# Adjacency penalties of the attention stage: the first edge type moved to a squared activation on the scalar engine, with a negated identity, a new constant and new semaphore accounting

A Trainium2 kernel in raw Bass, reviewed for correctness before it was run.

## The reference

~~~python
import numpy as np
import jax
import jax.numpy as jnp
def _softmax(x, axis=-1):
    return jax.nn.softmax(x, axis=axis)
def _gelu(x):
    return jax.nn.gelu(x, approximate=True)
def _silu(x):
    return jax.nn.silu(x)
def _sigmoid(x):
    return jax.nn.sigmoid(x)
def _layernorm(x, axis=-1, eps=1e-05):
    m = jnp.mean(x, axis=axis, keepdims=True)
    v = jnp.var(x, axis=axis, keepdims=True)
    return (x - m) / jnp.sqrt(v + eps)
def _scatter_add(tgt, idx, src, axis=0):
    return tgt.at[idx].add(src)
def _segment_sum(src, seg, n):
    return jax.ops.segment_sum(src, seg, n)
kernel_name = 'mk_adj_ffn_d1_adj_r2_1a37ab'
def setup_inputs(seed: int=0):
    np.random.seed(seed)
    _w = jnp.asarray
    def _rec_inputs():
        import jax
        import jax.numpy as jnp
        _gk = jax.random.key(seed)
        x = -0.0002422 + 1 * jax.random.normal(jax.random.fold_in(_gk, 1), (128, 128, 128), jnp.float32)
        _a = jax.random.bernoulli(jax.random.fold_in(_gk, 2), 0.125, (128, 128, 128))
        _a = jnp.logical_or(_a, jnp.swapaxes(_a, -1, -2))
        _a = jnp.logical_or(_a, jnp.eye(128, dtype=bool))
        adj = _a.astype(jnp.int32)
        return (x, adj)
    x, adj = _rec_inputs()
    def _L0_gnn_setup():
        import jax, jax.numpy as jnp
        import numpy as np
        NEG_INF = -9000000000000000.0
        LEAKY_SLOPE = 0.2
        key = jax.random.key(seed)
        k1, k2, k3, k4, k5, k6 = jax.random.split(key, 6)
        B, N, D = (256, 200, 128)
        hidden = jax.random.normal(k1, (B, N, D), dtype=jnp.float32)
        adj = jax.random.randint(k2, (B, N, N), 0, 5, dtype=jnp.int32)
        a0 = jax.random.normal(k3, (D,), dtype=jnp.float32)
        a1 = jax.random.normal(k4, (D,), dtype=jnp.float32)
        a2 = jax.random.normal(k5, (D,), dtype=jnp.float32)
        a3 = jax.random.normal(k6, (D,), dtype=jnp.float32)
        return {'hidden': hidden, 'adj': adj, 'a0': a0, 'a1': a1, 'a2': a2, 'a3': a3}
    _L0_gnn_all = _L0_gnn_setup()
    _L0_gnn_in = {k: v for k, v in _L0_gnn_all.items() if k in ('a0', 'a1', 'a2', 'a3')}
    del _L0_gnn_all
    def _L0_ffn_setup():
        import jax, jax.numpy as jnp
        import numpy as np
        D_MODEL = 128
        N_EXPERTS = 16
        HIDDEN = 256
        SCALE = 0.02
        key = jax.random.key(seed)
        ks = jax.random.split(key, 5)
        x = jax.random.normal(ks[0], (4, 4096, D_MODEL), dtype=jnp.float32)
        gate_w = jax.random.normal(ks[1], (D_MODEL, N_EXPERTS), dtype=jnp.float32) * SCALE
        gate_b = jnp.zeros((N_EXPERTS,), dtype=jnp.float32)
        w1 = jax.random.normal(ks[2], (N_EXPERTS, D_MODEL, HIDDEN), dtype=jnp.float32) * SCALE
        w2 = jax.random.normal(ks[3], (N_EXPERTS, D_MODEL, HIDDEN), dtype=jnp.float32) * SCALE
        w3 = jax.random.normal(ks[4], (N_EXPERTS, HIDDEN, D_MODEL), dtype=jnp.float32) * SCALE
        return {'x': x, 'gate_w': gate_w, 'gate_b': gate_b, 'w1': w1, 'w2': w2, 'w3': w3}
    _L0_ffn_all = _L0_ffn_setup()
    _L0_ffn_in = {k: v for k, v in _L0_ffn_all.items() if k in ('gate_w', 'gate_b', 'w1', 'w2', 'w3')}
    del _L0_ffn_all
    return {'x': x, 'adj': adj, 'L0_gnn_a0': _L0_gnn_in['a0'], 'L0_gnn_a1': _L0_gnn_in['a1'], 'L0_gnn_a2': _L0_gnn_in['a2'], 'L0_gnn_a3': _L0_gnn_in['a3'], 'L0_ffn_gate_w': _L0_ffn_in['gate_w'], 'L0_ffn_gate_b': _L0_ffn_in['gate_b'], 'L0_ffn_w1': _L0_ffn_in['w1'], 'L0_ffn_w2': _L0_ffn_in['w2'], 'L0_ffn_w3': _L0_ffn_in['w3']}
def reference(x, adj, L0_gnn_a0, L0_gnn_a1, L0_gnn_a2, L0_gnn_a3, L0_ffn_gate_w, L0_ffn_gate_b, L0_ffn_w1, L0_ffn_w2, L0_ffn_w3):
    import jax
    import jax.numpy as jnp
    def _L0_gnn_ref(hidden, adj, a0, a1, a2, a3):
        import jax, jax.numpy as jnp
        import numpy as np
        NEG_INF = -9000000000000000.0
        LEAKY_SLOPE = 0.2
        def edge_score(a):
            s = jnp.einsum('bid,bjd->bij', hidden * a, hidden)
            return jax.nn.leaky_relu(s, LEAKY_SLOPE)
        e0, e1, e2, e3 = (edge_score(a0), edge_score(a1), edge_score(a2), edge_score(a3))
        alpha = jnp.where(adj == 1, e0, NEG_INF)
        alpha = jnp.where(adj == 2, e1, alpha)
        alpha = jnp.where(adj == 3, e2, alpha)
        alpha = jnp.where(adj == 4, e3, alpha)
        alpha = jax.nn.softmax(alpha, axis=-1)
        return jnp.matmul(alpha, hidden)
    def _L0_ffn_ref(x, gate_w, gate_b, w1, w2, w3):
        import jax, jax.numpy as jnp
        import numpy as np
        D_MODEL = 128
        N_EXPERTS = 16
        HIDDEN = 256
        SCALE = 0.02
        n_experts = w1.shape[0]
        logits = jnp.einsum('bsd,de->bse', x, gate_w) + gate_b
        probs = jax.nn.softmax(logits, axis=-1)
        top_probs, top_idx = jax.lax.top_k(probs, 2)
        top_probs = top_probs / jnp.sum(top_probs, axis=-1, keepdims=True)
        dispatch = jnp.sum(jax.nn.one_hot(top_idx, n_experts, dtype=x.dtype) * top_probs[..., None], axis=-2)
        h1 = jnp.einsum('bsd,edh->bseh', x, w1)
        h2 = jnp.einsum('bsd,edh->bseh', x, w2)
        hidden = jax.nn.silu(h1) * h2
        expert_out = jnp.einsum('bseh,eho->bseo', hidden, w3)
        return jnp.einsum('bseo,bse->bso', expert_out, dispatch)
    x = x + _L0_gnn_ref(_layernorm(x, axis=-1), adj, L0_gnn_a0, L0_gnn_a1, L0_gnn_a2, L0_gnn_a3)
    x = x + _L0_ffn_ref(_layernorm(x, axis=-1), L0_ffn_gate_w, L0_ffn_gate_b, L0_ffn_w1, L0_ffn_w2, L0_ffn_w3)
    return x
_drawn_inputs = setup_inputs
def setup_inputs(seed=0):
    import zlib
    import numpy as np
    out = dict(_drawn_inputs(seed))
    spreads = {'L0_ffn_gate_b': (0.0, 0.8)}
    factors = {'L0_ffn_gate_w': 8.0, 'L0_ffn_w1': 8.0, 'L0_ffn_w2': 8.0, 'L0_ffn_w3': 8.0}
    for name, (base, spread) in spreads.items():
        noise = np.random.default_rng([zlib.crc32(name.encode()), seed]).standard_normal(out[name].shape)
        drawn = base * np.exp(spread * noise) if base else spread * noise
        out[name] = jnp.asarray(drawn.astype(out[name].dtype))
    for name, factor in factors.items():
        out[name] = (out[name] * factor).astype(out[name].dtype)
    return out
~~~

## The kernel before

This version passed the check below.

Parts that the change does not touch are left out, as marked.

~~~python
import concourse.bass as bass
from concourse import mybir
from contextlib import ExitStack
import math
def gnn_then_moe(nc: bass.Bass, x, adj, a0, a1, a2, a3, gate_w, gate_b, w1, w2, w3, out):
    f32, bf16, i32, u32, u16 = (mybir.dt.float32, mybir.dt.bfloat16, mybir.dt.int32, mybir.dt.uint32,
                                mybir.dt.uint16)
    ALU, ACT, AX = mybir.AluOpType, mybir.ActivationFunctionType, mybir.AxisListType.X
    ds = bass.ds
    P = 128
    B, N, D = x.shape
    E, _, H = w1.shape
    K = 4
    T = 4
    G = B // T
    C = T * D
    TOP = 2
    EPS = 1e-5
    SLOPE = 0.2
    NEG_INF = -9e15
    TOKENS = B * N
    HC = H // P
    ROW = D + 6
    ROW2 = ROW + D
    RSTD, SHIFT, G0, SLOT1, G1, DEST = range(D, ROW)
    GATE = [G0, G1]
    W2 = 2 * P
    EW = 2 * H + HC * D
    UNIT = 1024
    AREA = 18 * UNIT
    IDLE = AREA - 3 * W2
    ROWS = E // 2 * AREA
    UP = 2 * H
    S = 12
    SURE = (TOKENS - E * (W2 - 1)) // W2
    PAIRS = TOKENS // W2 - SURE
    TILES = SURE + E // 2 + PAIRS
    TURNS_EACH = TILES // S
    BITS = 18
    MARK = 1 << BITS
    NOWHERE = 1 << 26
    EARLY = G - 6
    EARLY_TURNS = (EARLY * T * P - E * (W2 - 1)) // W2 // S
    LAST = 5
    FREE = 3
    LISTS = 12
    PADS = LISTS + 5
# ... lines 48 to 54 left out
    TILE = wholes[:first] + spread(mixed[:-LAST], spread(lones, wholes[first:])) + mixed[-LAST:]
    COPIES = [sum({"whole": 1, "lone": 0, "mixed": 2}[TILE[i][0]] for i in range(j % S, j + 1, S))
              for j in range(TILES)]
    HB, SB, XQ = 4, 6, 6
    T2 = 2 * T
    first_list = nc.dram_tensor("first_list", (ROWS, ROW), f32, kind="Internal").ap()
    second_list = nc.dram_tensor("second_list", (ROWS, ROW2), f32, kind="Internal").ap()
    x_v = x.rearrange("b n d -> n b d")
    adj_v = adj.rearrange("b n m -> n b m")
    table_row = nc.dram_tensor("table_row", (P, TOP), i32, kind="Internal").ap()
    out_rows = out.rearrange("b n d -> (b n) d")
    ctx = ExitStack()
    with ctx:
        def sb(name, shape, dt=f32):
            return ctx.enter_context(nc.sbuf_tensor(name, shape, dt))
        def pb(name, shape, dt=f32):
            return ctx.enter_context(nc.psum_tensor(name, shape, dt))
        def sem(name):
            return ctx.enter_context(nc.semaphore(name))
        X = sb("X", [P, XQ, C])
        wts = sb("wts", [P, E * EW])
        ident = sb("ident", [P, P])
        late = sb("late", [P, S * 2 * UP])
        attn = late[:, FREE * 2 * UP:]
        hTa = attn[:, (2 * K + 6) * C:(3 * K + 6) * C].rearrange("p (k c) -> p k c", k=K), \
            attn[:, 0:K * C].rearrange("p (k c) -> p k c", k=K)
        score = attn[:, K * C:(K + 1) * C]
        prob = attn[:, (K + 1) * C:(K + 3) * C].rearrange("p (q c) -> p q c", q=2)
        adjt = attn[:, (K + 3) * C:(K + 5) * C].bitcast(i32).rearrange("p (q c) -> p q c", q=2)
        adjb = attn[:, (K + 5) * C:(K + 6) * C].bitcast(bf16)[:, 0:C]
        pen = attn[:, (K + 6) * C:(2 * K + 6) * C].bitcast(bf16).rearrange("p (q k c) -> p q k c", q=2, k=K)
        identb = sb("identb", [P, P], bf16)
        stats = sb("stats", [P, 2, 2, T, 3])
        veps = sb("veps", [P, 2, 2, T])
        norm = sb("norm", [P, 2, 2, T, 2])
        euler = sb("euler", [P, T2])
        minus_half = sb("minus_half", [P, 2, T])
        negmean = sb("negmean", [P, 2, T])
        h = sb("h", [P, HB, C])
        hT = sb("hT", [P, 2, C])
        acol = sb("acol", [P, K])
        probT = sb("probT", [P, C])
        negmax = sb("negmax", [P, 2, T])
        unused = sb("unused", [P, T])
        rowsum = sb("rowsum", [P, 2, T])
        rinv = sb("rinv", [P, 2, T])
        stage = sb("stage", [P, SB, T * ROW])
        x1T = sb("x1T", [P, C])
        mean = sb("mean", [P, P])
        gwc = sb("gwc", [P, E])
        scaled = sb("scaled", [P, T, E])
        gwt = sb("gwt", [P, E])
# ... lines 107 to 180 left out
        TURNS = 4
# ... lines 182 to 186 left out
        bank = [pb(f"bank{i}", [P, 512]) for i in range(4)]
        psS = pb("psS", [P, T, K * D])
        psT, psE, psO, psL = bank
        psG = [psS[:, 0, :], psS[:, 1, :]]
        psU = [psS[:, 2, :], psS[:, 3, :]]
        psX = [psT[:, 0:W2], psT[:, W2:2 * W2]]
        psY = [psO[:, 0:W2], psO[:, W2:2 * W2]]
        s_const = sem("s_const")
        s_const2 = sem("s_const2")
        s_base = sem("s_base")
        s_small = sem("s_small")
        s_x = [sem(f"s_xg{i}") for i in range(XQ)]
        s_adj = [sem(f"s_adj{i}") for i in range(2)]
        s_turn2 = sem("s_turn2")
        s_turn = sem("s_turn")
        s_w = sem("s_w")
        s_st1 = sem("s_st1")
        s_ve = sem("s_ve")
        s_rs = sem("s_rs")
        s_sh = sem("s_sh")
        s_neg = sem("s_neg")
        s_h = sem("s_h")
        s_hTp = sem("s_hTp")
        s_hT = sem("s_hT")
        s_hTa = sem("s_hTa")
        s_S = sem("s_S")
        s_adjb = sem("s_adjb")
        s_pen = sem("s_pen")
        s_sel = sem("s_sel")
        s_nm = sem("s_nm")
        s_leaky = sem("s_leaky")
        s_prob = sem("s_prob")
        s_probTp = sem("s_probTp")
        s_probT = sem("s_probT")
        s_O = sem("s_O")
        s_rinv = sem("s_rinv")
        s_x1 = sem("s_x1")
        s_st2 = sem("s_st2")
        s_x1Tp = sem("s_x1Tp")
        s_x1T = sem("s_x1T")
        s_wmean = sem("s_wmean")
        s_gwc = sem("s_gwc")
        s_scaled = sem("s_scaled")
        s_L = sem("s_L")
# ... lines 231 to 260 left out
        s_lone = sem("s_lone")
        s_par = sem("s_par")
        s_padded = [sem(f"s_padded{r}") for r in range(TOP)]
        s_in = [sem(f"s_in{i}") for i in range(S)]
        s_we = [sem(f"s_we{i}") for i in range(S)]
        s_xn = [sem(f"s_xn{i}") for i in range(TURNS)]
        s_xTp = [sem(f"s_xTp{i}") for i in range(TURNS)]
        s_xT = [sem(f"s_xT{i}") for i in range(TURNS)]
        s_G = [sem(f"s_G{i}") for i in range(TURNS)]
        s_U = [sem(f"s_U{i}") for i in range(TURNS)]
        s_silu = [sem(f"s_silu{i}") for i in range(TURNS)]
        s_hid = [sem(f"s_hid{i}") for i in range(TURNS)]
        s_Y = [sem(f"s_Y{i}") for i in range(TURNS)]
        s_y = [sem(f"s_y{i}") for i in range(TURNS)]
        s_z = [sem(f"s_z{i}") for i in range(S)]
        CONSTS = 11
        AT = 2 * T * E
        def stage_v(p):
            return stage[:, p, :].rearrange("p (t c) -> p t c", t=T)
        def stage_pair(j):
            return stage[:, ds(2 * j % SB, 2), :].rearrange("p a (t c) -> p (a t) c", t=T)
        def wait(eng, s, value):
            if not isinstance(value, int) or value > 0:
                eng.wait_ge(s, value)
        def wait_apart(eng, *waits):
            waits = [(s, v if isinstance(v, int) else eng.snap(v)) for s, v in waits]
            eng.wait_ge(s_const, CONSTS)
            for s, value in waits:
                wait(eng, s, value)
        LAST_LAG = 1
        def steps(body):
            for s in range(-1, G + LAST_LAG):
                body(s, lambda lag: 0 <= s - lag < G)
        def pair(s, lag):
            return (s - lag) // 2 if 0 < s - lag < G and (s - lag) % 2 else None
        def norms(s):
            return slice(0 if s + 1 < G else 1, 2 if 0 <= s - 4 < G else 1)
        def tiles(eng, body, ahead, r, turns=1, between=None):
            first, end = r * TILES, (r + 1) * TILES
            def fixed(j):
# ... lines 301 to 308 left out
                    body(n, u, lambda d: True)
            for j in range(last * S, end + 1):
                fixed(j)
        def wait_in(eng, n, u, d):
            wait(eng, s_in[(u + d) % S], (n + (u + d) // S + 1) * 32)
        def done(eng, sems, n, u, d):
            wait(eng, sems[(u + d) % TURNS], n * (S // TURNS) + (u + d) // TURNS + 1)
        block = ctx.enter_context(nc.Block())
        @block.sync
        def _(sp):
            def load_x(g):
                wait(sp, s_x1, g - XQ + 1)
                sp.dma_start(X[:, g % XQ, :].rearrange("p (t d) -> p t d", t=T),
                             x_v[:, ds(g * T, T), :]).then_inc(s_x[g % XQ], 16)
            def load_adj(g):
                wait(sp, s_adjb, g - 1)
                sp.dma_start(adjt[:, g % 2, :].rearrange("p (t d) -> p t d", t=T),
                             adj_v[:, ds(g * T, T), :]).then_inc(s_adj[g % 2], 16)
            def load_expert(e):
                sp.dma_start(wts[:, ds(e * EW, H)], w1[ds(e, 1), :, :].rearrange("e d h -> d (e h)")
                             ).then_inc(s_w, 16)
                sp.dma_start(wts[:, ds(e * EW + H, H)], w2[ds(e, 1), :, :].rearrange("e d h -> d (e h)")
                             ).then_inc(s_w, 16)
                sp.dma_start(wts[:, ds(e * EW + 2 * H, HC * D)].rearrange("p (c o) -> p c o", c=HC),
                             w3[ds(e, 1), :, :].rearrange("e (c p) o -> p (e c) o", p=P)).then_inc(s_w, 16)
            load_x(0)
            load_adj(0)
            load_x(1)
            for k, a in enumerate((a0, a1, a2, a3)):
                sp.dma_start(acol[:, k:k + 1], a.rearrange("(d o) -> d o", o=1)).then_inc(s_small, 16)
            sp.dma_start(gwt[:, :], gate_w).then_inc(s_small, 16)
# ... lines 340 to 366 left out
            LISTS = ((first_list, ROW), (second_list, ROW2))
# ... lines 368 to 421 left out
                sp.sem_inc(s_turn, 1)
            for j in range(S):
                load_tile(1, j)
            load_whole_turns(1, whole_word)
            sp.wait_ge(s_padded[1], (E + 1) * 16)
            for j in range(EARLY_TURNS * S, TILES):
                load_tile(1, j)
            for u in range(S):
                sp.wait_ge(s_z[u], 2 * TURNS_EACH * 32)
        @block.gpsimd
        def _(pool):
            nc.gpsimd.memset(ident[:, :], 0.0).then_inc(s_const2, 1)
            nc.gpsimd.memset(ones[:, :], 1.0).then_inc(s_const2, 1)
            nc.gpsimd.memset(minus_half[:, :, :], -0.5).then_inc(s_const, 1)
            nc.gpsimd.memset(before[:, :], 0.0).then_inc(s_const, 1)
            nc.gpsimd.memset(euler[:, :], math.e).then_inc(s_const, 1)
            nc.gpsimd.memset(zeroE[:, :], 0.0).then_inc(s_const, 1)
            nc.gpsimd.memset(padding[:, :, :], 0.0).then_inc(s_const2, 1)
            nc.gpsimd.iota(eiota[:, :], [[1, E]], base=0, channel_multiplier=0,
                           allow_small_or_imprecise_dtypes=True).then_inc(s_const, 1)
            nc.gpsimd.iota(tileno[:, :], [[0, 1]], base=0, channel_multiplier=1,
                           allow_small_or_imprecise_dtypes=True).then_inc(s_const, 1)
            nc.gpsimd.iota(entry[:, :], [[1, 3 * E]], base=0, channel_multiplier=0,
                           allow_small_or_imprecise_dtypes=True).then_inc(s_const2, 1)
            nc.gpsimd.iota(nine[:, :], [[9, E]], base=0, channel_multiplier=0,
                           allow_small_or_imprecise_dtypes=True).then_inc(s_const2, 1)
            nc.gpsimd.iota(odd[:, :], [[0, E // 2], [1, 2]], base=0, channel_multiplier=0,
                           allow_small_or_imprecise_dtypes=True).then_inc(s_const2, 1)
            nc.gpsimd.iota(dest[:, :], [[N, B]], base=0, channel_multiplier=1).then_inc(s_const, 1)
            nc.gpsimd.iota(parity_i[:, :], [[0, 1]], base=0, channel_multiplier=1).then_inc(s_par, 1)
            nc.gpsimd.memset(unit[:, :], 0.0).then_inc(s_const2, 1)
            pool.wait_ge(s_const2, 7)
            nc.gpsimd.memset(unit[0:1, :], float(UNIT)).then_inc(s_const, 1)
            nc.gpsimd.affine_select(out=ident[:, :], in_=ident[:, :], compare_op=ALU.not_equal, fill=1.0,
                                    base=0, pattern=[[-1, P]], channel_multiplier=1).then_inc(s_const, 1)
            nc.gpsimd.affine_select(out=lower[:, :], in_=ones[:, :], compare_op=ALU.is_gt, fill=0.0,
                                    base=0, pattern=[[1, P]], channel_multiplier=-1).then_inc(s_const, 1)
            nc.gpsimd.memset(padding[:, :, SLOT1:SLOT1 + 1].bitcast(i32), NOWHERE).then_inc(s_pad, 1)
            nc.gpsimd.memset(padding[:, :, DEST:DEST + 1].bitcast(i32), NOWHERE).then_inc(s_pad, 1)
            nc.gpsimd.memset(takensum[:, :], 0.0).then_inc(s_const, 1)
            def places_and_norms(g):
                wait(pool, s_scat[g % SB], g // SB * (T * 16))
                pool.wait_ge(s_sh, g + 6)
                nc.gpsimd.tensor_copy(stage_v(g % SB)[:, :, DEST].bitcast(i32), dest[:, ds(g * T, T)]
                                      ).then_inc(s_dest, 1)
                nc.gpsimd.tensor_copy(stage_v(g % SB)[:, :, RSTD:SHIFT + 1], norm[:, g % 2, 1, :, :]
                                      ).then_inc(s_dest, 1)
            def norms_of(s):
                ln, b = norms(s), s % 2
                wait(pool, s_st1, min(s + 2, G))
                wait(pool, s_st2, s - 3)
                nc.gpsimd.tensor_scalar(veps[:, b, ln, :], stats[:, b, ln, :, 2], 1.0 / D, EPS, ALU.mult, ALU.add
                                        ).then_inc(s_ve, 1)
                wait(pool, s_sh, s + 1)
                nc.gpsimd.tensor_scalar(negmean[:, ln, :], stats[:, b, ln, :, 1], -1.0, None, ALU.mult
                                        ).then_inc(s_neg, 1)
                pool.wait_ge(s_ve, s + 2)
                wait(pool, s_h, min(s, G))
                wait(pool, s_scaled, s - 5)
                wait(pool, s_dest, 2 * (s - 6) + 2)
                nc.gpsimd.tensor_tensor(norm[:, b, ln, :, 0], veps[:, b, ln, :], minus_half[:, ln, :],
                                        ALU.pow).then_inc(s_rs, 1)
                pool.wait_ge(s_rs, s + 2)
                pool.wait_ge(s_neg, s + 2)
                nc.gpsimd.tensor_tensor(norm[:, b, ln, :, 1], negmean[:, ln, :], norm[:, b, ln, :, 0], ALU.mult
                                        ).then_inc(s_sh, 1)
            def second_gate(j):
                grp = stage_pair(j)
                pool.wait_ge(s_g1, j + 1)
                nc.gpsimd.tensor_tensor(grp[:, :, G1], e2[:, j % 2, :], grp[:, :, G0], ALU.mult).then_inc(s_g2, 1)
            def send(g):
                pool.wait_ge(s_dest, 2 * g + 2)
                pool.wait_ge(s_slot, g // 2 + 1)
                pool.wait_ge(s_g2, g // 2 + 1)
                for t in range(T):
                    pool.indirect_dma_start(
                        first_list[:, :], bass.IndirectOffsetOnAxis(ap=slot[:, g % SB, t:t + 1], axis=0),
                        stage_v(g % SB)[:, t, :], None).then_inc(s_scat[g % SB], 16)
            def step(s, on):
                if on(5):
# ... lines 502 to 507 left out
            def ratio(j):
                pool.wait_ge(s_gap, j + 1)
                wait(pool, s_g2, j - 1)
                nc.gpsimd.tensor_tensor(e2[:, j % 2, :], euler[:, :], gap[:, j % 2, :], ALU.pow).then_inc(s_e2p, 1)
            steps(step)
            places_and_norms(G - 4)
# ... lines 514 to 536 left out
            def first_out(n, u, on):
                if on(-1):
# ... lines 539 to 541 left out
                    for k in range(2):
                        pool.indirect_dma_start(
                            second_list[:, :],
                            bass.IndirectOffsetOnAxis(ap=xin[:, u, k, SLOT1:SLOT1 + 1].bitcast(i32), axis=0),
                            xin[:, u, k, :], None, bounds_check=ROWS - 1, oob_is_err=False
                        ).then_inc(s_z[u], 16)
            def second_out(n, u, on):
                if on(-1):
# ... lines 550 to 552 left out
                    for k in range(2):
                        pool.indirect_dma_start(
                            out_rows[:, :],
                            bass.IndirectOffsetOnAxis(ap=xin[:, u, k, DEST:DEST + 1].bitcast(i32), axis=0),
                            xin[:, u, k, 0:D], None, bounds_check=TOKENS - 1, oob_is_err=False
                        ).then_inc(s_z[u], 16)
            tiles(pool, first_out, 0, 0, 1, last_groups)
# ... lines 560 to 563 left out
        def _(act):
            act.wait_ge(s_const, CONSTS)
            nc.scalar.activation(unused[:, :], minus_half[:, 0, :], ACT.Exp)
            def ratio(j):
# ... lines 568 to 570 left out
            def weights(g):
# ... lines 572 to 574 left out
                for t in range(T):
                    c = slice(t * D, (t + 1) * D)
                    last = nc.scalar.activation(prob[:, p, c], prob[:, p, c], ACT.Exp, bias=negmax[:, p, t:t + 1],
                                                accum_out=rowsum[:, p, t:t + 1])
                last.then_inc(s_prob, 1)
            def turned_weights(g):
                act.wait_ge(s_probTp, g + 1)
                wait(act, s_O, g)
                nc.scalar.activation(probT[:, :], psO[:, :], ACT.Copy).then_inc(s_probT, 1)
            def turned_rows(g):
                act.wait_ge(s_x1Tp, g + 1)
                wait(act, s_L, g)
                nc.scalar.activation(x1T[:, :], psE[:, :], ACT.Copy).then_inc(s_x1T, 1)
            def step(s, on):
                b = s % 2
                if on(0):
                    act.wait_ge(s_adj[s % 2], (s // 2 + 1) * 16)
                    wait(act, s_pen, s)
                    nc.scalar.activation(adjb, adjt[:, s % 2, :], ACT.Copy).then_inc(s_adjb, 1)
                if pair(s, 6) is not None:
                    ratio(pair(s, 6))
                if s == 0:
                    act.wait_ge(s_small, 6 * 16)
                if on(0):
                    act.wait_ge(s_hTp, s + 1)
                    wait(act, s_S, s - 1)
                    nc.scalar.activation(hT[:, s % 2, :], psT[:, :], ACT.Copy)
                    for k in range(K):
                        last = nc.scalar.activation(hTa[s % 2][:, k, :], psT[:, :], ACT.Copy, scale=acol[:, k:k + 1])
                    last.then_inc(s_hT, 1)
                if on(2):
                    weights(s - 2)
                if on(-1):
                    g = s + 1
                    act.wait_ge(s_sh, s + 2)
                    wait(act, s_O, g - HB + 1)
                    for t in range(T):
                        last = nc.scalar.activation(h[:, g % HB, t * D:(t + 1) * D], X[:, g % XQ, t * D:(t + 1) * D],
                                                    ACT.Identity, scale=norm[:, b, 0, t, 0:1],
                                                    bias=norm[:, b, 0, t, 1:2])
                    last.then_inc(s_h, 1)
                if on(2):
# ... lines 617 to 621 left out
            def tile(r, n, u, on):
# ... lines 623 to 632 left out
                if on(2) and r == 0:
                    k = (u + 2) % S
                    wait_in(act, n, u, 2)
                    for t in range(2):
                        last = nc.scalar.activation(xin[:, k, t, ROW:ROW2], xin[:, k, t, 0:D], ACT.Identity,
                                                    scale=xin[:, k, t, RSTD:RSTD + 1], bias=xin[:, k, t, SHIFT:SHIFT + 1])
                    last.then_inc(s_xn[k % TURNS], 1)
            def pad(r, rows, width, e):
# ... lines 641 to 670 left out
        def _(dve):
            v = nc.vector
            def constants():
                dve.wait_ge(s_const, CONSTS)
                for r in range(TOP):
                    v.tensor_scalar(sign[:, r, 0, :], odd[:, :], -2.0, 1.0, ALU.mult, ALU.add).then_inc(s_base, 1)
                v.scalar_tensor_tensor(up[:, :], odd[:, :], float(AREA // UNIT // 2 - 1), nine[:, :], ALU.mult, ALU.add
                                       ).then_inc(s_base, 1)
                dve.wait_ge(s_base, 3)
                for r in range(TOP):
                    v.tensor_tensor(base[:, r * E:(r + 1) * E], up[:, :], sign[:, r, 0, :], ALU.mult
                                    ).then_inc(s_base, 1)
                v.tensor_scalar(upr[:, :], up[:, :], float(UNIT), None, ALU.mult).then_inc(s_base, 1)
                dve.wait_ge(s_base, 6)
                for r in range(TOP):
                    v.scalar_tensor_tensor(fstart[:, r, :], odd[:, :], -float(P), upr[:, :], ALU.mult, ALU.add
                                           ).then_inc(s_base, 1)
                    v.tensor_copy(base[32:33, r * E:(r + 1) * E], odd[32:33, :])
                v.tensor_copy(unit[32:33, :], ones[32:33, :])
                for a in (1, 2):
                    v.tensor_copy(sign[:, :, a, :], sign[:, :, 0, :])
                v.tensor_copy(early[:, 1, :], zeroE[:, 0:E])
                v.tensor_copy(skip[:, 0, :], zeroE[:, :])
                v.tensor_copy(skip[:, 1, :], zeroE[:, :])
                v.tensor_scalar(mean[:, :], ident[:, :], 0.0, 1.0 / D, ALU.mult, ALU.add)
                v.tensor_copy(identb[:, :], ident[:, :]).then_inc(s_base, 1)
            def places():
                dve.wait_ge(s_par, 1)
                dve.wait_ge(s_base, 9)
                link(v.tensor_scalar(parity_i[:, :], parity_i[:, :], 1, W2.bit_length() - 1, ALU.bitwise_and,
                                     ALU.logical_shift_left))
                v.tensor_scalar(swap[:, :], parity_i[:, :], -float(W2), None, ALU.add)
                link(v.scalar_tensor_tensor(nine[:, :], eiota[:, :], float(MARK), upr[:, :], ALU.mult, ALU.add))
                for r in range(TOP):
                    for a in (0, 1):
                        v.scalar_tensor_tensor(place[:, r, a, :], odd[:, :], swap[:, 0:1], nine[:, :], ALU.mult, ALU.add)
                    last = v.scalar_tensor_tensor(place[:, r, 2, :], odd[:, :], -float(P), nine[:, :], ALU.mult, ALU.add)
                link(last)
            links = [0]
            def link(ins):
                links[0] += 1
# ... lines 712 to 715 left out
            def early_list():
# ... lines 717 to 724 left out
                link(v.tensor_tensor_scan(eupto[:, :], early[:, 0, :], zeroE[:, 0:E], 0.0, ALU.add, ALU.add))
                v.tensor_scalar(epast[:, :], eupto[:, :], tileno[:, 0:1], None, ALU.is_le)
                link(v.tensor_tensor(ebehind[:, :], eupto[:, :], early[:, 0, :], ALU.subtract))
                v.tensor_reduce(ewhich[:, :], epast[:, :], AX, ALU.add)
                link(v.tensor_scalar(ewithin[:, :], ebehind[:, :], -1.0, tileno[:, 0:1], ALU.mult, ALU.add))
                v.tensor_tensor(emine[:, :], entry[:, 0:E], ewhich[:, 0:1].to_broadcast([P, E]), ALU.is_equal)
                link(v.scalar_tensor_tensor(estep[:, :], ewithin[:, :], float(P), sign[:, 0, 0, :], ALU.mult, ALU.mult))
                link(v.tensor_tensor(eword[:, :], estep[:, :], place[:, 0, 0, :], ALU.add))
                link(v.tensor_tensor(emyword[:, :], emine[:, :], eword[:, :], ALU.mult))
                v.tensor_reduce(etable[:, :], emyword[:, :], AX, ALU.add).then_inc(s_etab, 1)
            def select(g):
                dve.wait_ge(s_S, g + 1)
                wait(dve, s_leaky, g)
                v.tensor_reduce(score.rearrange("p (t d) -> p t d", t=T),
                                psS[:, :, :].rearrange("p t (k d) -> p t d k", k=K), AX, ALU.max
                                ).then_inc(s_sel, 1)
            def inverse_sums(g):
# ... lines 742 to 750 left out
            def leaky(g):
                dve.wait_ge(s_sel, g + 1)
                wait(dve, s_probTp, g - 1)
                v.scalar_tensor_tensor(prob[:, g % 2, :], score, SLOPE, score, ALU.mult, ALU.max
                                       ).then_inc(s_leaky, 1)
            def scale(g):
                dve.wait_ge(s_L, g + 1)
                dve.wait_ge(s_sh, g + 6)
# ... lines 759 to 770 left out
            def route(j):
# ... lines 772 to 774 left out
                else:
                    dve.wait_ge(s_e2p, j + 1 - (G // 2 - 2))
                v.tensor_scalar(den[:, :], e2[:, q, :], 1.0, None, ALU.add).then_inc(s_den, 1)
                dve.wait_ge(s_cum, j + 1)
                dve.wait_ge(s_L, min(2 * j + 3, G))
# ... lines 780 to 790 left out
                                    apply_absolute_value=True)
                    v.tensor_reduce(slot[:, ds(2 * j % SB, 2), :].rearrange("p a t -> p (a t)"),
                                    hit[:, :, 0:E], AX, ALU.add, apply_absolute_value=True).then_inc(s_slot, 1)
            def new_rows(g):
                dve.wait_ge(s_O, g + 1)
                dve.wait_ge(s_rinv, g + 1)
                wait(dve, s_scat[g % SB], g // SB * (T * 16))
                for t in range(T):
                    last = v.scalar_tensor_tensor(stage_v(g % SB)[:, t, 0:D], psO[:, t * D:(t + 1) * D],
                                                  rinv[:, g % 2, t:t + 1], X[:, g % XQ, t * D:(t + 1) * D],
                                                  ALU.mult, ALU.add)
                last.then_inc(s_x1, 1)
            def penalties(g):
                dve.wait_ge(s_adjb, g + 1)
                wait(dve, s_S, g - 1)
                for k in range(K):
                    last = v.tensor_scalar(pen[:, g % 2, k, :], adjb, float(k + 1), NEG_INF / SLOPE,
                                           ALU.not_equal, ALU.mult)
                last.then_inc(s_pen, 1)
            def second_stats(g):
                dve.wait_ge(s_x1, g + 1)
                wait(dve, s_sh, g + 4)
                for t in range(0, T, 2):
                    last = two_stats(g % 2, 1, t, stage_v(g % SB)[:, t:t + 2, 0:D].rearrange("p t d -> p d t"))
                last.then_inc(s_st2, 1)
            def top(g):
                h0 = g % 2
                dve.wait_ge(s_logit, g + 1)
                wait(dve, s_oh, g // 2)
                for t in range(T):
                    last = v.max(best[:, h0 * T + t, :], logit[:, t, :])
                last.then_inc(s_best, 1)
# ... lines 823 to 842 left out
            def step(s, on):
# ... lines 844 to 853 left out
                if on(5):
                    scale(s - 5)
                if on(2):
                    negative_max(s - 2)
# ... lines 858 to 860 left out
                if on(5):
                    logits(s - 5)
                if pair(s, 6) is not None:
                    route(pair(s, 6))
                if on(3) and s < G:
# ... lines 866 to 929 left out
            def lists(j):
# ... lines 931 to 963 left out
                if j == 3:
                    v.tensor_scalar(real_i[:, :], left_f[:, :], float((TURNS_EACH - 1) * 32), None, ALU.add
                                    ).then_inc(s_real, 1)
                    v.tensor_scalar(idle[:, :], which[:, :], 3.0 * E - 0.5, None, ALU.is_gt)
                    v.tensor_tensor(mine[:, :, :], entry[:, :].unsqueeze(1).to_broadcast(every),
                                    which[:, :].unsqueeze(2).to_broadcast(every), ALU.is_equal)
                    link(v.tensor_tensor(within2[:, :, :], within[:, :, :], skip[:, :, :], ALU.add))
                if j == 4:
                    link(v.scalar_tensor_tensor(within3[:, :, :], within2[:, :, :], float(P),
                                                sign[:, :, :, :].rearrange("p r a e -> p r (a e)"), ALU.mult, ALU.mult))
                    link(v.tensor_tensor(within4[:, :, :], within3[:, :, :],
# ... lines 975 to 978 left out
                if j == 6:
                    v.scalar_tensor_tensor(table[:, :], idle[:, :], float(IDLE), word[:, :], ALU.mult, ALU.add
                                           ).then_inc(s_tab, 1)
            def tile(r, n, u, on):
# ... lines 983 to 999 left out
        def _(pe):
            mm = nc.tensor.matmul
            pe.wait_ge(s_const, CONSTS)
            def step(s, on):
                def turn_rows():
                    pe.wait_ge(s_h, s + 1)
                    wait(pe, s_hT, s)
                    for t in range(T):
                        last = nc.tensor.transpose(psT[:, t * D:(t + 1) * D], h[:, s % HB, t * D:(t + 1) * D],
                                                   ident[:, :])
                    last.then_inc(s_hTp, 1)
                if on(0) and s != 1:
                    turn_rows()
                if s == 0:
                    pe.wait_ge(s_small, 6 * 16)
                    pe.wait_ge(s_base, 9)
                    mm(psL[:, 0:E], mean[:, :], gwt[:, :], start=True, stop=True).then_inc(s_wmean, 1)
                if on(1):
                    g = s - 1
                    pe.wait_ge(s_hT, g + 1)
                    wait(pe, s_sel, g)
                    for t in range(T):
                        if s == 1 and t == T // 2:
                            turn_rows()
                        mm(psS[:, t, :], hT[:, g % 2, t * D:(t + 1) * D], hTa[g % 2][:, :, t * D:(t + 1) * D],
                           start=True, stop=False)
                    pe.wait_ge(s_pen, g + 1)
                    for t in range(T):
                        last = mm(psS[:, t, :], identb[:, :], pen[:, g % 2, :, t * D:(t + 1) * D],
                                  start=False, stop=True)
                    last.then_inc(s_S, 1)
                if s == G:
                    pe.wait_ge(s_etab, 1)
                    mm(psT[0:1, P:2 * P], etable[:, 0:1], ident[:, :], start=True, stop=True).then_inc(s_etabT, 1)
                if on(2):
                    turn_weights(s - 2)
                if on(4):
                    turn_new_rows(s - 4)
                if on(2):
                    weighted_sums(s - 2)
                if pair(s, 5) is not None and s < G:
                    places_taken(pair(s, 5))
                if on(4):
                    gates(s - 4)
            def turn_weights(g):
                pe.wait_ge(s_prob, g + 1)
                wait(pe, s_x1, g)
                for t in range(T):
                    last = nc.tensor.transpose(psO[:, t * D:(t + 1) * D], prob[:, g % 2, t * D:(t + 1) * D],
                                               ident[:, :])
                last.then_inc(s_probTp, 1)
            def turn_new_rows(g):
                pe.wait_ge(s_x1, g + 1)
                wait(pe, s_x1T, g)
                for t in range(T):
                    last = nc.tensor.transpose(psE[:, t * D:(t + 1) * D], stage_v(g % SB)[:, t, 0:D], ident[:, :])
                last.then_inc(s_x1Tp, 1)
            def weighted_sums(g):
                pe.wait_ge(s_probT, g + 1)
                for t in range(T):
                    c = slice(t * D, (t + 1) * D)
                    last = mm(psO[:, c], probT[:, c], h[:, g % HB, c], start=True, stop=True)
                last.then_inc(s_O, 1)
            def places_taken(j):
# ... lines 1064 to 1066 left out
                LE = TOP * E
                at = psL[:, AT:AT + T2 * LE].rearrange("p (t e) -> p t e", e=LE)
                oh = onehot[:, j % 2, :, :]
                mm(at, unit[:, :], base[:, :].unsqueeze(1).to_broadcast([P, T2, LE]), start=True, stop=False)
                mm(at, lower[:, :], oh, start=False, stop=False)
                for t in range(T2 - 1):
                    n = T2 - 1 - t
                    mm(at[:, t + 1:, :], ones[:, :], oh[:, t:t + 1, :].to_broadcast([P, n, LE]),
                       start=False, stop=False)
                mm(at, ones[:, :], before[:, :].unsqueeze(1).to_broadcast([P, T2, LE]), start=False, stop=True
                   ).then_inc(s_cum, 1)
            def gates(g):
# ... lines 1079 to 1082 left out
                if g + 5 == EARLY + 6:
                    pe.wait_ge(s_before, EARLY // 2)
                    at = AT + T2 * TOP * E
                    mm(psL[:, at:at + E], ones[:, :], before[:, 0:E], start=True, stop=True).then_inc(s_ecount, 1)
                for t in range(T):
                    c = (g % 2 * T + t) * E
# ... lines 1089 to 1092 left out
            def last_groups(j):
# ... lines 1094 to 1111 left out
                if j == LISTS - 2:
                    pe.wait_ge(s_before, G // 2)
                    pe.wait_ge(s_hit, G // 2)
                    mm(psL[:, 0:TOP * E], ones[:, :], before[:, :], start=True, stop=True).then_inc(s_count, 1)
            def expert(word):
                return (word >> BITS) & (E - 1)
# ... lines 1118 to 1196 left out
_INS = ['x', 'adj', 'L0_gnn_a0', 'L0_gnn_a1', 'L0_gnn_a2', 'L0_gnn_a3', 'L0_ffn_gate_w', 'L0_ffn_gate_b',
        'L0_ffn_w1', 'L0_ffn_w2', 'L0_ffn_w3']
_OUTS = [((128, 128, 128), 'float32')]
def kernel(**inputs):
# ... lines 1201 to 1206 left out
    for name in _INS:
        a = _np.ascontiguousarray(inputs[name])
        arrays[f"in_{name}_dram"] = a
        args.append(nc.dram_tensor(f"in_{name}_dram", a.shape, _mybir.dt.from_np(a.dtype), kind="ExternalInput").ap())
    for i, (shape, dtype) in enumerate(_OUTS):
        dt = _mybir.dt.from_np(_np.dtype(dtype))
        args.append(nc.dram_tensor(f"out_{i}_dram", shape, dt, kind="ExternalOutput").ap())
# ... lines 1214 to 1218 left out
~~~

## The change

The change shares the building of the adjacency penalties between two engines. For the first `SQUARES` edge types, ScalarE computes `(ROOT*adj - ROOT*(k+1))**2`, which is zero where the type matches and at least 2^56 elsewhere; VectorE builds the remaining types with `not_equal` and `mult`. The penalties are now positive, so the accumulating matmul uses a negated identity, `minusb`. A constant column `shift` holds the biases, and `s_squares` orders the new writes against the adjacency loads and the matmuls.

~~~diff
--- before.py
+++ after.py
@@ -16,9 +16,10 @@
     C = T * D
     TOP = 2
     EPS = 1e-5
     SLOPE = 0.2
-    NEG_INF = -9e15
+    ROOT = 2.0 ** 28
+    SQUARES = 1
     TOKENS = B * N
     HC = H // P
     ROW = D + 6
     ROW2 = ROW + D
@@ -82,13 +83,14 @@
         prob = attn[:, (K + 1) * C:(K + 3) * C].rearrange("p (q c) -> p q c", q=2)
         adjt = attn[:, (K + 3) * C:(K + 5) * C].bitcast(i32).rearrange("p (q c) -> p q c", q=2)
         adjb = attn[:, (K + 5) * C:(K + 6) * C].bitcast(bf16)[:, 0:C]
         pen = attn[:, (K + 6) * C:(2 * K + 6) * C].bitcast(bf16).rearrange("p (q k c) -> p q k c", q=2, k=K)
-        identb = sb("identb", [P, P], bf16)
+        minusb = sb("minusb", [P, P], bf16)
         stats = sb("stats", [P, 2, 2, T, 3])
         veps = sb("veps", [P, 2, 2, T])
         norm = sb("norm", [P, 2, 2, T, 2])
         euler = sb("euler", [P, T2])
+        shift = sb("shift", [P, SQUARES])
         minus_half = sb("minus_half", [P, 2, T])
         negmean = sb("negmean", [P, 2, T])
         h = sb("h", [P, HB, C])
         hT = sb("hT", [P, 2, C])
@@ -211,8 +213,9 @@
         s_hTa = sem("s_hTa")
         s_S = sem("s_S")
         s_adjb = sem("s_adjb")
         s_pen = sem("s_pen")
+        s_squares = sem("s_squares")
         s_sel = sem("s_sel")
         s_nm = sem("s_nm")
         s_leaky = sem("s_leaky")
         s_prob = sem("s_prob")
@@ -272,9 +275,9 @@
         s_hid = [sem(f"s_hid{i}") for i in range(TURNS)]
         s_Y = [sem(f"s_Y{i}") for i in range(TURNS)]
         s_y = [sem(f"s_y{i}") for i in range(TURNS)]
         s_z = [sem(f"s_z{i}") for i in range(S)]
-        CONSTS = 11
+        CONSTS = 13
         AT = 2 * T * E
         def stage_v(p):
             return stage[:, p, :].rearrange("p (t c) -> p t c", t=T)
         def stage_pair(j):
@@ -320,9 +323,9 @@
                 wait(sp, s_x1, g - XQ + 1)
                 sp.dma_start(X[:, g % XQ, :].rearrange("p (t d) -> p t d", t=T),
                              x_v[:, ds(g * T, T), :]).then_inc(s_x[g % XQ], 16)
             def load_adj(g):
-                wait(sp, s_adjb, g - 1)
+                wait(sp, s_squares, g - 1)
                 sp.dma_start(adjt[:, g % 2, :].rearrange("p (t d) -> p t d", t=T),
                              adj_v[:, ds(g * T, T), :]).then_inc(s_adj[g % 2], 16)
             def load_expert(e):
                 sp.dma_start(wts[:, ds(e * EW, H)], w1[ds(e, 1), :, :].rearrange("e d h -> d (e h)")
@@ -433,8 +436,10 @@
             nc.gpsimd.memset(ident[:, :], 0.0).then_inc(s_const2, 1)
             nc.gpsimd.memset(ones[:, :], 1.0).then_inc(s_const2, 1)
             nc.gpsimd.memset(minus_half[:, :, :], -0.5).then_inc(s_const, 1)
             nc.gpsimd.memset(before[:, :], 0.0).then_inc(s_const, 1)
+            for k in range(SQUARES):
+                nc.gpsimd.memset(shift[:, k:k + 1], -ROOT * (k + 1)).then_inc(s_const, 1)
             nc.gpsimd.memset(euler[:, :], math.e).then_inc(s_const, 1)
             nc.gpsimd.memset(zeroE[:, :], 0.0).then_inc(s_const, 1)
             nc.gpsimd.memset(padding[:, :, :], 0.0).then_inc(s_const2, 1)
             nc.gpsimd.iota(eiota[:, :], [[1, E]], base=0, channel_multiplier=0,
@@ -590,8 +595,13 @@
                 if on(0):
                     act.wait_ge(s_adj[s % 2], (s // 2 + 1) * 16)
                     wait(act, s_pen, s)
                     nc.scalar.activation(adjb, adjt[:, s % 2, :], ACT.Copy).then_inc(s_adjb, 1)
+                    wait(act, s_S, s - 1)
+                    for k in range(SQUARES):
+                        last = nc.scalar.activation(pen[:, s % 2, k, :], adjt[:, s % 2, :], ACT.Square,
+                                                    scale=ROOT, bias=shift[:, k:k + 1])
+                    last.then_inc(s_squares, 1)
                 if pair(s, 6) is not None:
                     ratio(pair(s, 6))
                 if s == 0:
                     act.wait_ge(s_small, 6 * 16)
@@ -692,9 +702,9 @@
                 v.tensor_copy(early[:, 1, :], zeroE[:, 0:E])
                 v.tensor_copy(skip[:, 0, :], zeroE[:, :])
                 v.tensor_copy(skip[:, 1, :], zeroE[:, :])
                 v.tensor_scalar(mean[:, :], ident[:, :], 0.0, 1.0 / D, ALU.mult, ALU.add)
-                v.tensor_copy(identb[:, :], ident[:, :]).then_inc(s_base, 1)
+                v.tensor_scalar(minusb[:, :], ident[:, :], -1.0, None, ALU.mult).then_inc(s_base, 1)
             def places():
                 dve.wait_ge(s_par, 1)
                 dve.wait_ge(s_base, 9)
                 link(v.tensor_scalar(parity_i[:, :], parity_i[:, :], 1, W2.bit_length() - 1, ALU.bitwise_and,
@@ -802,10 +812,10 @@
                 last.then_inc(s_x1, 1)
             def penalties(g):
                 dve.wait_ge(s_adjb, g + 1)
                 wait(dve, s_S, g - 1)
-                for k in range(K):
-                    last = v.tensor_scalar(pen[:, g % 2, k, :], adjb, float(k + 1), NEG_INF / SLOPE,
+                for k in range(SQUARES, K):
+                    last = v.tensor_scalar(pen[:, g % 2, k, :], adjb, float(k + 1), ROOT * ROOT,
                                            ALU.not_equal, ALU.mult)
                 last.then_inc(s_pen, 1)
             def second_stats(g):
                 dve.wait_ge(s_x1, g + 1)
@@ -1023,10 +1033,11 @@
                             turn_rows()
                         mm(psS[:, t, :], hT[:, g % 2, t * D:(t + 1) * D], hTa[g % 2][:, :, t * D:(t + 1) * D],
                            start=True, stop=False)
                     pe.wait_ge(s_pen, g + 1)
+                    pe.wait_ge(s_squares, g + 1)
                     for t in range(T):
-                        last = mm(psS[:, t, :], identb[:, :], pen[:, g % 2, :, t * D:(t + 1) * D],
+                        last = mm(psS[:, t, :], minusb[:, :], pen[:, g % 2, :, t * D:(t + 1) * D],
                                   start=False, stop=True)
                     last.then_inc(s_S, 1)
                 if s == G:
                     pe.wait_ge(s_etab, 1)
~~~

## The check

The check is the build for the chip, then a run in the instruction-level simulator with its race detector on. The run must end, and the outputs must be finite and agree with the reference within bounds. The ways it can end:

A. it passes
B. a data race: two accesses to the same memory (SBUF, PSUM or DRAM) that nothing orders, a PSUM bank conflict among them
C. a semaphore race: a wait that different increments can meet, or an increment or clear that is not ordered with a wait and can change what the wait sees
D. deadlock or hang: instructions wait on each other for ever, whether the build finds the cycle, the simulator stops, or the run times out
E. NaN or inf turns up in an output or on the way
F. wrong values: finite, but they differ from the reference by more than the check allows
G. a read of memory that was never written or still holds another tile's data, or an access out of bounds
H. the build refuses the kernel: no space, an operand or instruction that the hardware rules do not allow, or a check of the builder such as low-precision accumulation
I. the chip stops the program with an error

## The review, before the run

**Constants and `s_const`.** ACT, DVE and PE wait on this semaphore. ACT opens with `act.wait_ge(s_const, CONSTS)`, PE with `pe.wait_ge(s_const, CONSTS)`, and DVE's `constants()` and `wait_apart` use the same value. The change moves `CONSTS` from 11 to 13.

The increments in the gpsimd block before the change were these:
- Six before `dest`: `minus_half` 1, `before` 2, `euler` 3, `zeroE` 4, `eiota` 5, `tileno` 6.
- Five from there on: `dest` 7, `unit[0:1]` 8, `ident` select 9, `lower` 10, `takensum` 11.

That is exactly the old value. The other memsets and iotas count on `s_const2` (seven, matching `pool.wait_ge(s_const2, 7)`), `s_par` or `s_pad`.

The only new increment is `nc.gpsimd.memset(shift[:, k:k + 1], -ROOT * (k + 1)).then_inc(s_const, 1)` inside `for k in range(SQUARES)`. With `SQUARES = 1` it runs once, so the total is 12. A wait for 13 is never met. The value 13 would fit `SQUARES = 2`.

Left-out lines could hold another increment. However, the old kernel would then have had 12 increments against waits for 11, and such a wait would not have covered all the constants. The exact match of 11 argues against it.

With 12 against 13, ACT, DVE and PE stop at their first instruction. Pool finishes its constants and stops in `norms_of` on `s_st1`, which nobody raises. SP issues its first loads and then stops on semaphores that the compute engines raise. Nothing can release them.

**`adjt` reuse: safe.** `load_adj(g)` waits for `s_squares >= g - 1`, so the Square of group g-2 has read the slot. The Copy into `adjb` precedes it on ACT's in-order queue.

**`pen` reuse: safe.** ACT writes `pen[:, s % 2, 0, :]` after `wait(act, s_S, s - 1)`, that is, after the matmuls of group s-2 have read that slot. DVE writes k = 1..3 of the slot behind the same bound. The two write disjoint columns. PE waits for both `s_pen >= g + 1` and `s_squares >= g + 1` before reading.

**No cycle from the new wait.** `s_S = s - 1` comes from PE's step s-1, which needs ACT's step s-2 and DVE's penalties of group s-2. ACT already waited for that same value before writing `hT` in the same step.

**`s_adjb` and `s_base`: counts unchanged.** `s_adjb` still rises once per group. `minusb` replaces `identb` with one increment, so `s_base >= 9` stands.

**Numerics: safe.** For adj 0 the argument is -2^28 and its square is 2^56, exact in bf16; for adj 1 it is 0. `minusb` holds -1 on the diagonal. The masked score is about -7.2e16, and about -1.4e16 after the leaky slope, so its exponential is 0. The reference sets the adjacency diagonal to 1, so no row is fully masked. Types 1 to 3 get the same 2^56 from DVE.

**Operand rules and space.** Int32 input to a bf16 output is already used for `adjb`. Bias is a `[P, 1]` fp32 column. The Trainium skill's page "ScalarE: Activation LUTs" allows an immediate scale with a pointer bias. `shift` adds 4 bytes per partition and there is one more semaphore; neither looks likely to exhaust a limit, although the full SBUF total is not visible.

**Least trusted place:** `CONSTS = 13` beside `SQUARES = 1`.

Chances: A 3%, B 1%, C 1%, D 92%, E 0.5%, F 1%, G 0.5%, H 1%, I 0%.

Forecast: D

## The result

The version deadlocked.

~~~text
DeadlockException: Deadlock detected!
simulate(): machine quiescent with 27 timeline(s) still parked — deadlock:
  core 0 I-10356: parked on SemWait { wait: SyncWait { sync_type: semaphore, id: 100, ant_name: Some("s_const"), wait_mode: sem_ge_imm, wait_value: Some(13), wait_reg: None }, receive_overhead_ns: 12 }
  core 0 I-3831: parked on SemWait { wait: SyncWait { sync_type: semaphore, id: 115, ant_name: Some("s_st1"), wait_mode: sem_ge_imm, wait_value: Some(2), wait_reg: None }, receive_overhead_ns: 35 }
  core 0 I-3833: parked on DeviceAcquire { device: Engine { engine: Pool, component: WAIT_STAGE }, role: OTHER, parts: DeviceParts { mask: 65535, mode: 0 } }
  core 0 I-3835: parked on DeviceAcquire { device: Engine { engine: Pool, component: WAIT_STAGE }, role: OTHER, parts: DeviceParts { mask: 65535, mode: 0 } }
  core 0 I-3837: parked on DeviceAcquire { device: Engine { engine: Pool, component: WAIT_STAGE }, role: OTHER, parts: DeviceParts { mask: 65535, mode: 0 } }
  core 0 I-5542: parked on SemWait { wait: SyncWait { sync_type: semaphore, id: 100, ant_name: Some("s_const"), wait_mode: sem_ge_imm, wait_value: Some(13), wait_reg: None }, receive_overhead_ns: 8 }
  core 0 I-5544: parked on DeviceAcquire { device: Engine { engine: Activation, component: WAIT_STAGE }, role: OTHER, parts: DeviceParts { mask: 65535, mode: 0 } }
  core 0 I-5545: parked on DeviceAcquire { device: Engine { engine: Activation, component: WAIT_STAGE }, role: OTHER, parts: DeviceParts { mask: 65535, mode: 0 } }
  core 0 I-5546: parked on DeviceAcquire { device: Engine { engine: Activation, component: WAIT_STAGE }, role: OTHER, parts: DeviceParts { mask: 65535, mode: 0 } }
  core 0 I-5547: parked on DeviceAcquire { device: Engine { engine: Activation, component: WAIT_STAGE }, role: OTHER, parts: DeviceParts { mask: 65535, mode: 0 } }
  core 0 I-5549: parked on DeviceAcquire { device: Engine { engine: Activation, component: WAIT_STAGE }, role: OTHER, parts: DeviceParts { mask: 65535, mode: 0 } }
  core 0 I-5550: parked on DeviceAcquire { device: Engine { engine: Activation, component: WAIT_STAGE }, role: OTHER, parts: DeviceParts { mask: 65535, mode: 0 } }
  core 0 I-5552: parked on DeviceAcquire { device: Engine { engine: Activation, component: WAIT_STAGE }, role: OTHER, parts: DeviceParts { mask: 65535, mode: 0 } }
  core 0 I-65: parked on SemWait { wait: SyncWait { sync_type: semaphore, id: 127, ant_name: Some("s_squares"), wait_mode: sem_ge_imm, wait_value: Some(1), wait_reg: None }, receive_overhead_ns: 0 }
[cut]
~~~

## The repair

A later version passed the same check. Against the failing version:

~~~diff
--- before.py
+++ after.py
@@ -270,19 +270,19 @@
         s_xTp = [sem(f"s_xTp{i}") for i in range(TURNS)]
         s_xT = [sem(f"s_xT{i}") for i in range(TURNS)]
         s_G = [sem(f"s_G{i}") for i in range(TURNS)]
         s_U = [sem(f"s_U{i}") for i in range(TURNS)]
         s_silu = [sem(f"s_silu{i}") for i in range(TURNS)]
         s_hid = [sem(f"s_hid{i}") for i in range(TURNS)]
         s_Y = [sem(f"s_Y{i}") for i in range(TURNS)]
         s_y = [sem(f"s_y{i}") for i in range(TURNS)]
         s_z = [sem(f"s_z{i}") for i in range(S)]
-        CONSTS = 13
+        CONSTS = 12
         AT = 2 * T * E
         def stage_v(p):
             return stage[:, p, :].rearrange("p (t c) -> p t c", t=T)
         def stage_pair(j):
             return stage[:, ds(2 * j % SB, 2), :].rearrange("p a (t c) -> p (a t) c", t=T)
         def wait(eng, s, value):
             if not isinstance(value, int) or value > 0:
                 eng.wait_ge(s, value)
         def wait_apart(eng, *waits):
~~~

## Why

The fault is the pair `SQUARES = 1` and `CONSTS = 13`. The wait value went up by two, while the only increment added to `s_const` runs once.

All visible increments of `s_const` stand at the top of the gpsimd block. After the change, in code order, they are:
- `minus_half` 1, `before` 2, `shift` 3
- `euler` 4, `zeroE` 5, `eiota` 6, `tileno` 7
- `dest` 8, `unit[0:1]` 9, the `ident` select 10
- `lower` 11, `takensum` 12

The third comes from `for k in range(SQUARES):`, which makes one trip. Thirteen would need two trips.

The waiters stand as follows:
- **ACT:** its block opens with `act.wait_ge(s_const, CONSTS)`, ahead of every Copy and Square.
- **PE:** its block has `pe.wait_ge(s_const, CONSTS)` ahead of every matmul.
- **DVE:** the wait is the first line of `constants()`. Where that function is called is left out.

Pool's 12 increments all come before its calls to `norms_of`. Pool therefore holds nothing back; it has no thirteenth increment to give. The root is a wait that no instruction can meet, not a ring of engines that each delay an increment.

The tool text agrees. Two parked instructions wait on `s_const` with `wait_value: Some(13)`. I-5542 is followed by entries parked on the Activation wait stage, so it fits ACT's opening wait. I-10356 belongs to another engine, which the text does not name.

The other waits are consequences:
- **SP:** I-65 waits for `s_squares` to reach 1. PE's own wait for that value lies behind its `s_const` wait, so this one fits SP. The line `wait(sp, s_squares, g - 1)` gives 1 at g = 2, so the SP program stopped at the third adjacency load. Only ACT's Square activation raises `s_squares`, and it lies behind ACT's opening wait.
- **Pool:** I-3831 waits for `s_st1` to reach 2, with Pool entries parked behind it. `wait(pool, s_st1, min(s + 2, G))` gives 2 at s = 0. This suggests that the call for s = -1 had passed, so one increment of `s_st1` had arrived. The lines that raise `s_st1` are left out. A likely order is that DVE makes the first statistics before `constants()` and the rest after it.

The repair is the single line `CONSTS = 12`. It cures the fault and does not merely silence the check. The wait now equals the number of increments, so it still covers every constant counted on `s_const`, `shift` among them, before ACT's Square reads it. The repaired version passed with the race detector on.

The two runs also settle the count. The later version got past a wait for 12, and this one never reached 13. Their code differs only in the wait value, so exactly 12 increments of `s_const` can arrive while its waiters are still held.

The rest of the change was left alone by the repair and passed: `minusb`, the positive penalties, the Square activation, the `s_squares` waits and the `s_S` wait on ACT. None of it belongs to the fault.

The evidence does not settle which engine I-10356 belongs to, what the cut entries are, or why 13 was written.

## On a chip

It would do harm on a chip: a wait for 13 on a semaphore that is raised 12 times never completes, so ACT and PE would hang at their first wait, and the execute would be expected to time out (not run). This rests on the counts in the code and on the Trainium skill's page "Debugging Trainium Hangs", which lists unsatisfiable semaphore waits among the usual causes of a kernel hang.

## The review in hindsight

The review was right. The deciding step was to count the old increments of `s_const` one by one, find "exactly the old value" of 11, and then add the single trip of the `SQUARES` loop: "so the total is 12. A wait for 13 is never met." It also handled the left-out lines properly, by asking what a hidden increment would have meant for the old kernel.

One real flaw lies in the account of the stall. The review said that "ACT, DVE and PE stop at their first instruction" and that nobody raises `s_st1`. The tool shows Pool waiting for `s_st1` to reach 2. By `min(s + 2, G)` that is the call for s = 0, so one increment had very probably arrived.

The DVE wait sits inside `constants()`, and the order in which DVE calls it is not printed. The claim about DVE therefore needed a reservation. It did not affect the forecast.

## What to carry to other kernels

When a shared start-up semaphore is waited on by a hand-kept total, recount every increment after a change, and multiply each one inside a loop by its actual trip count. A total below the count can let an engine start before some constants are written; a total above it stops every waiter for ever. Where a constant such as `SQUARES` sets the number of increments, deriving the total from it would keep the two together (not run here). In the tool's list of parked waits, look first for a value that no set of increments can reach, and then check whether the other waits follow from it.
